# A change to a kernel

A Trainium2 kernel in raw Bass for eight cores. Each change is traced through the code before it is run; then its result is given, and at the end why.

## The inputs

The reference program's inputs, by name, type and shape, before any split over the cores:

~~~text
L0_attn_hidden_states: float32 [8, 2048, 2048]
L0_attn_slope_rate: float32 [16, 1, 1]
L0_attn_w_qkv: float32 [6144, 2048]
L0_attn_w_gate: float32 [2048, 2048]
L0_attn_w_out: float32 [2048, 2048]
L0_attn_norm_w: float32 [2048]
L0_ffn_pweight: float32 [2048, 2048, 4]
L0_ffn_nweight: float32 [2048, 2048, 4]
L0_ffn_exps: float32 [4]
L0_ffn_bexps: float32 [4]
L0_ffn_mask_weight: float32 [4]
L0_ffn_scale: float32 [1]
L0_ffn_pbias: float32 [2048, 4]
L0_ffn_nbias: float32 [2048, 4]
L0_ffn_biasscale: float32 [1]
~~~

## The kernel

This version passes the check below. Parts that the changes do not touch are left out, as marked.

~~~python
import contextlib
import numpy as np
import concourse.bass as bass
import concourse.mybir as mybir
from concourse.bass_utils import run_bass_kernel_spmd
F32 = mybir.dt.float32
BF16 = mybir.dt.bfloat16
I32 = mybir.dt.int32
AF = mybir.ActivationFunctionType
ALU = mybir.AluOpType
NCORES = 8
T = 2048
D = 2048
NH = 16
HD = 128
NTT = T // 128
NFC = D // 128
NTG = T // 512
NBITS = 4
NW = 5
NX = 5
NHEADG = NH * 16
NG = NFC * NTG
_CO = {}
_off = 0
for _name, _w in [("id", 128), ("rampq", 128), ("idx", 128), ("tri", 128), ("rampk", 1),
                  ("slope", NH), ("pb2", NH * NBITS), ("nb2", NH * NBITS), ("exps", NBITS),
                  ("mw", NBITS), ("bexps", NBITS), ("scale", 1), ("bscale", 1)]:
# ... lines 29 to 75 stand in the diff
        order[G + 2].append(("wc", u, 0))
        order[G + 3].append(("wc", u, 1))
    for g in range(NTG):
        order[NHEADG + 6].append(("rb", g, 0))
    return order, pieces
def build_program():
    nc = bass.Bass("TRN2", target_bir_lowering=False)
    def din(name, shape):
# ... lines 84 to 90 stand in the diff
    normw_ap = din("normw", (128, NH))
    outT_ap = nc.dram_tensor("outT", [D, T], F32, kind="ExternalOutput").ap()
    wffn_dram = nc.dram_tensor("wffn_scr", [NFC, 128, NFC * 128], BF16, kind="Internal").ap()
    es = contextlib.ExitStack()
    def sb(stack, name, shape, dtype):
        return stack.enter_context(nc.sbuf_tensor(name, list(shape), dtype))
    def ps(name):
        return es.enter_context(nc.psum_tensor(name, [128, 512], F32))
    pP = [ps(f"pP{i}") for i in range(3)]
    pTR = es.enter_context(nc.psum_tensor("pTR", [128, 1024], BF16))
    pKV = ps("pKV")
    pSC = ps("pSC")
    pO = ps("pO")
    pSS = ps("pSS")
    pX = [pO[:].bitcast(BF16), pSS[:].bitcast(BF16)]
    pRB = [pKV, pSC, pO, pKV]
    id_bf = sb(es, "id_bf", (128, 128), BF16)
    ones_w = sb(es, "ones_w", (128, 224), BF16)
    biasW = sb(es, "biasW", (128, NFC), F32)
    normw = sb(es, "normw_sb", (128, NH), F32)
    kdec = sb(es, "kdec", (128, NH), F32)
    bd = sb(es, "bd", (128, NH), F32)
# ... lines 113 to 149 stand in the diff
    sT = [sb(esH, f"sT{i}", (128, 512), BF16) for i in range(2)]
    kv_f = sb(esH, "kv_f", (128, 512), F32)
    sq = [sb(esH, f"sq{i}", (128, 512), BF16) for i in range(2)]
    esH.close()
    esD = contextlib.ExitStack()
    xT_fc = [sb(esD, f"xT_fc{i}", (128, T), F32) for i in range(2)]
    g_t = [sb(esD, f"g_t{i}", (128, 512), BF16) for i in range(2 * NTG)]
# ... lines 157 to 160 left out
    rsq_rep = sb(esD, "rsq_rep", (128, T), F32)
    s1 = [sb(esD, f"s1_{i}", (128, 512), F32) for i in range(2)]
    outb = [sb(esD, f"outb{i}", (128, 512), F32) for i in range(4)]
    esD.close()
    def cc(name):
        a, b = _CO[name]
        return csb[:, a:b]
    semstack = contextlib.ExitStack()
    def sem(name):
# ... lines 170 to 175 stand in the diff
    d_pn = [sem(f"d_pn{i}") for i in range(2)]
    d_wst = [sem(f"d_wst{i}") for i in range(2)]
    d_xT = [sem(f"d_xT{i}") for i in range(2)]
    d_out = [sem(f"d_out{i}") for i in range(4)]
    pe_x = sem("pe_x")
    pe_proj = sem("pe_proj")
    pe_tr = sem("pe_tr")
    pe_kv = sem("pe_kv")
    pe_sc = sem("pe_sc")
    pe_o = sem("pe_o")
    pe_ss = sem("pe_ss")
    pe_rb = sem("pe_rb")
    v_own = sem("v_own")
    v_id = sem("v_id")
# ... lines 190 to 195 stand in the diff
    v_kvb = sem("v_kvb")
    v_sT = sem("v_sT")
    v_q = sem("v_q")
    v_gate = sem("v_gate")
    v_og = sem("v_og")
    v_w = sem("v_w")
    v_ry = sem("v_ry")
    v_rsq = sem("v_rsq")
# ... lines 204 to 209 stand in the diff
    a_xev = sem("a_xev")
    a_proj = sem("a_proj")
    a_sq = sem("a_sq")
    a_pn = sem("a_pn")
    a_rb = sem("a_rb")
    a_rt = sem("a_rt")
    order, pieces = make_order()
# ... lines 217 to 234 stand in the diff
            if tt > 0:
                e.wait_ge(a_xev, 2 * tt)
            for half in range(2):
                for s in range(8):
                    fc = half * 8 + s
# ... lines 240 to 272 stand in the diff
                    j = 4 * c + i
                    r = e.matmul(pSC[:, i * 128:(i + 1) * 128], k_dim[:, j * 128:(j + 1) * 128],
                                 q_dim[:, j * 128:(j + 1) * 128], start=True, stop=True)
                r.then_inc(pe_sc, 1)
            elif kind == "o":
                e.wait_ge(v_q, 4 * h + c + 1)
                if h == 0 and c >= 2:
                    e.wait_ge(v_kvb, c + 1)
                if 4 * h + c > 0:
                    e.wait_ge(v_og, 4 * h + c)
                for i in range(4):
                    j = 4 * c + i
# ... lines 285 to 291 stand in the diff
                e.wait_ge(a_sq, 4 * h + c + 1)
# ... lines 293 to 330 stand in the diff
                    if a == 0:
                        e.wait_ge(v_rsq, 1)
                    if a == 3:
                        e.wait_ge(a_rb, 1)
                    e.matmul(pRB[a][:], sel_f[:, a * 128:(a + 1) * 128], rv[:],
                             start=True, stop=True).then_inc(pe_rb, 1)
    def vector_program(e):
        own = [0]
        def mark(i):
            own[0] += 1
            i.then_inc(v_own, 1)
        def settle():
            e.wait_ge(v_own, own[0])
        def token_stats(tt):
            e.wait_ge(d_x[tt % NX], 16 * (tt // NX + 1))
            for p in range(4):
                i = e.bn_stats(out=bns[:, tt * 24 + 6 * p:tt * 24 + 6 * p + 6],
# ... lines 348 to 376 stand in the diff
                            scalar1=mv[:, 2 * tt:2 * tt + 1], scalar2=r_c[:, tt:tt + 1],
# ... lines 378 to 393 stand in the diff
                    e.wait_ge(v_kvb, n)
                last = 3 if c < 3 else 2
                for i in range(last + 1):
                    if c == 0 and i == 0:
                        r = e.tensor_copy(out=kv_f[:, 0:128], in_=pKV[:, 0:128])
                    else:
                        p = (i + 3) % 4
                        if i > 0:
                            settle()
# ... lines 403 to 413 left out
            elif kind == "sc":
                e.wait_ge(pe_sc, n + 1)
                e.tensor_tensor(out=sT[c % 2][:].rearrange("p (j m) -> p j m", m=128),
                                in0=pSC[:].rearrange("p (j m) -> p j m", m=128),
                                in1=mask_all[:, h * 128:(h + 1) * 128].unsqueeze(1).broadcast_to(
                                    [128, 4, 128]), op=ALU.mult).then_inc(v_sT, 1)
                qv = q_dim[:, c * 512:(c + 1) * 512].rearrange("p (j m) -> p j m", m=128)
                e.tensor_tensor(out=qv, in0=qv,
                                in1=qdec_all[:, h * 128:(h + 1) * 128].unsqueeze(1).broadcast_to(
                                    [128, 4, 128]), op=ALU.mult).then_inc(v_q, 1)
            elif kind == "o":
                e.wait_ge(a_sq, n + 1)
                e.wait_ge(v_gate, n + 1)
                e.scalar_tensor_tensor(out=O_sb[:, h * T + c * 512:h * T + (c + 1) * 512], in0=pO[:],
                                       scalar=normw[:, h:h + 1], in1=gate[:, c * 512:(c + 1) * 512],
                                       op0=ALU.mult, op1=ALU.mult).then_inc(v_og, 1)
        def weight_piece(u, part):
            b = u % 2
            if part == 0:
                e.wait_ge(a_pn, 2 * u + 2)
                mark(e.tensor_sub(out=pnr[b][:, 0:2048], in0=pnr[b][:, 0:2048],
                                  in1=pnr[b][:, 2048:4096]))
                settle()
                mark(e.tensor_scalar_mul(out=wacc[:], in0=pnr[b][:, 0:512], scalar1=cpos[:, 0:1]))
                settle()
                mark(e.scalar_tensor_tensor(out=wacc[:], in0=pnr[b][:, 512:1024], scalar=cpos[:, 1:2],
                                            in1=wacc[:], op0=ALU.mult, op1=ALU.add))
                return
            settle()
            mark(e.scalar_tensor_tensor(out=wacc[:], in0=pnr[b][:, 1024:1536], scalar=cpos[:, 2:3],
                                        in1=wacc[:], op0=ALU.mult, op1=ALU.add))
            settle()
            if u >= 2:
# ... lines 447 to 459 stand in the diff
        settle()
        mark(e.tensor_scalar_mul(out=bacc[:], in0=btr[:, 0, :], scalar1=bx[:, 0:1]))
        for n in range(1, NBITS):
            settle()
            mark(e.scalar_tensor_tensor(out=bacc[:], in0=btr[:, n, :], scalar=bx[:, n:n + 1],
                                        in1=bacc[:], op0=ALU.mult, op1=ALU.add))
# ... lines 466 to 508 stand in the diff
                    if fc == 0:
                        e.wait_ge(a_rb, tg + 1)
                    e.tensor_tensor(out=s1[par][:], in0=pP[G % 3][:],
                                    in1=rsq_rep[:, tg * 512:(tg + 1) * 512],
                                    op=ALU.mult).then_inc(v_mulr, 1)
                    e.wait_ge(v_mulr, gi + 1)
                    e.wait_ge(a_proj, NHEADG + gi + 1)
                    e.tensor_tensor(out=s1[par][:], in0=s1[par][:], in1=g_t[gi % 8][:],
                                    op=ALU.mult).then_inc(v_mulg, 1)
                    e.wait_ge(v_mulg, gi + 1)
                    if tg == 0:
                        e.wait_ge(d_xT[fc % 2], 16 * (fc // 2 + 1))
                    if gi >= 4:
                        e.wait_ge(d_out[ob], 16 * (gi // 4))
                    e.tensor_tensor(out=outb[ob][:], in0=s1[par][:],
# ... lines 524 to 530 stand in the diff
                    e.wait_ge(pe_o, 4 * NH)
                    mark(e.memset(sel_f[:], 0.0))
                    settle()
                    for g in range(NTG):
                        e.memset(sel_f[32 * g:32 * g + 1, g * 128:(g + 1) * 128], 1.0)
                    e.tensor_scalar(out=ry[:], in0=pSS[:], scalar1=1.0 / D, scalar2=1e-6,
                                    op0=ALU.mult, op1=ALU.add).then_inc(v_ry, 1)
                    e.wait_ge(a_rt, 1)
                    mark(e.reciprocal(out=rv[:], in_=rt[:]))
                    settle()
                    mark(e.tensor_mul(out=rt[:], in0=rv[:], in1=rv[:]))
                    settle()
                    mark(e.tensor_mul(out=rt[:], in0=rt[:], in1=ry[:]))
                    settle()
                    mark(e.tensor_scalar(out=rt[:], in0=rt[:], scalar1=-0.5, scalar2=1.5,
# ... lines 546 to 553 stand in the diff
            for kind, a, b in order[G]:
                if kind == "wc":
                    weight_piece(a, b)
    def scalar_program(e):
        def x_evict(tt):
            xv = xnT[:].rearrange("p (c t) -> p c t", t=T)
            for half in range(2):
                e.wait_ge(pe_x, 2 * tt + half + 1)
                e.copy(out=xv[:, half * 8:(half + 1) * 8, tt * 128:(tt + 1) * 128],
                       in_=pX[half].rearrange("p (s t) -> p s t", t=128)).then_inc(a_xev, 1)
        e.wait_ge(v_ramp, 1)
        for h in range(NH):
            e.activation(out=qdec_all[:, h * 128:(h + 1) * 128], in_=cc("rampq"), func=AF.Exp,
                         scale=nslope[:, h:h + 1])
            e.activation(out=mask_all[:, h * 128:(h + 1) * 128], in_=cc("idx"), func=AF.Exp,
                         scale=nslope[:, h:h + 1])
        e.activation(out=kdec[:], in_=krel[:], func=AF.Exp, scale=-1.0)
        e.activation(out=bd[:], in_=cc("slope"), func=AF.Exp, scale=-128.0).then_inc(a_dec, 1)
# ... lines 572 to 605 stand in the diff
                elif kind == "o":
                    n = 4 * a + b
                    e.wait_ge(pe_o, n + 1)
                    if n >= 2:
                        e.wait_ge(pe_ss, n - 1)
                    e.activation(out=sq[b % 2][:], in_=pO[:], func=AF.Square).then_inc(a_sq, 1)
                elif kind == "ss" and a == NH - 1 and b == 3:
                    e.wait_ge(v_ry, 1)
                    e.activation(out=rt[:], in_=ry[:], func=AF.Sqrt).then_inc(a_rt, 1)
                elif kind == "wt":
                    if b == 0:
                        e.wait_ge(d_pn[a % 2], 16 * (a // 2 + 1))
                    half = pnr[a % 2][:, b * 2048:(b + 1) * 2048]
                    e.activation(out=half, in_=half, func=AF.Tanh, scale=0.5).then_inc(a_pn, 1)
                elif kind == "rb":
                    e.wait_ge(pe_rb, a + 1)
                    e.copy(out=rsq_rep[:, a * 512:(a + 1) * 512], in_=pRB[a][:]).then_inc(a_rb, 1)
    def sync_program(e):
        def spill(u):
            e.wait_ge(v_w, u + 1)
# ... lines 626 to 633 stand in the diff
        def load_xT(fc):
            e.dma_start(out=xT_fc[fc % 2][:],
                        in_=xT_ap[fc * 128:(fc + 1) * 128, :]).then_inc(d_xT[fc % 2], 16)
        e.dma_start(out=csb[:], in_=consts_ap).then_inc(d_cst, 16)
        for tt in range(NTT):
            if tt >= NX:
                e.wait_ge(v_xn, tt - NX + 1)
            e.dma_start(out=xtile[tt % NX][:],
                        in_=x_ap[tt * 128:(tt + 1) * 128, :]).then_inc(d_x[tt % NX], 16)
            if tt == 3:
                e.dma_start(out=normw[:], in_=normw_ap).then_inc(d_nw, 16)
# ... lines 645 to 653 stand in the diff
        for fc in range(NFC):
            for tg in range(NTG):
                gi = 4 * fc + tg
                e.wait_ge(v_fin, gi + 1)
                e.dma_start(out=outT_ap[fc * 128:(fc + 1) * 128, tg * 512:(tg + 1) * 512],
                            in_=outb[gi % 4][:]).then_inc(d_out[gi % 4], 16)
            if fc + 2 < NFC:
                load_xT(fc + 2)
            if fc + 3 < NFC:
                load_ffn(fc + 3)
        for i in range(4):
# ... lines 665 to 684 stand in the diff
                    load_piece(u + 2)
    with nc.Block() as block:
        @block.tensor
        def _(e):
            tensor_program(e)
        @block.vector
        def _(e):
            vector_program(e)
        @block.scalar
        def _(e):
            scalar_program(e)
        @block.sync
        def _(e):
            sync_program(e)
        @block.gpsimd
        def _(e):
# ... lines 701 to 704 left out
def host_inputs(inputs):
    def arr(name):
        return np.asarray(inputs[name], dtype=np.float32)
    x = arr("L0_attn_hidden_states")
    slope = arr("L0_attn_slope_rate").reshape(NH)
    w_qkv = arr("L0_attn_w_qkv").reshape(NH, 3, HD, NFC, 128)
    w_gate = arr("L0_attn_w_gate").reshape(NH, 1, HD, NFC, 128)
# ... lines 712 to 715 left out
    C = np.ascontiguousarray
# ... lines 717 to 720 left out
    p = np.arange(128, dtype=np.float32).reshape(128, 1)
    m = np.arange(128, dtype=np.float32).reshape(1, 128)
    setc("id", np.eye(128, dtype=np.float32))
    setc("rampq", m + 1.0)
    setc("idx", np.maximum(m - p, 0.0))
    setc("tri", (m >= p).astype(np.float32))
    setc("rampk", 127.0 - p)
    setc("slope", slope.reshape(1, NH))
    setc("pb2", arr("L0_ffn_pbias").reshape(NH, 128, NBITS).transpose(1, 0, 2).reshape(128, NH * NBITS))
    setc("nb2", arr("L0_ffn_nbias").reshape(NH, 128, NBITS).transpose(1, 0, 2).reshape(128, NH * NBITS))
    setc("exps", arr("L0_ffn_exps").reshape(1, NBITS))
    setc("mw", arr("L0_ffn_mask_weight").reshape(1, NBITS))
# ... lines 733 to 745 stand in the diff
        "normw": C(norm_w.reshape(NH, 128).T),
    }
    in_maps = []
    for c in range(NCORES):
        im = dict(shared)
        im["x"] = C(x[c])
        im["xT"] = C(x[c].T)
        in_maps.append(im)
# ... lines 754 to 760 left out
~~~

## The check

Each version is built for the chip and then run in the instruction-level simulator with its race detector on. The run must end, and the outputs must be finite and agree with the reference within bounds. A version can fail by a data race, a semaphore race, a deadlock, NaN or inf, wrong values, a read of memory that it has not written, or a refusal by the build. The simulator fills memory that was never written with NaN and refuses most reads of bytes that still belong to an earlier tile.

## Change 1, to the kernel above

~~~diff
--- before.py
+++ after.py
@@ -29,47 +29,71 @@
     _CO[_name] = (_off, _off + _w)
     _off += _w
 CW = _off
-def head_group(G):
-    h, s = G // 16, G % 16
-    return (h, s // 4, s % 4) if h else (0, s % 4, s // 4)
-def group_of(h, sel, tg):
-    return 16 * h + 4 * sel + tg if h else 4 * tg + sel
-def slab_done(w):
-    return 13 + w if w < 4 else 4 * (w + 1)
-def out_slab(w):
-    b = w - 64
-    if b == 0 or (b % 2 == 1 and b < 31):
-        return ("F", (b + 1) // 2)
-    return ("O", 15 if b == 31 else b // 2 - 1)
-def out_group(G):
-    kind, fc = out_slab(G // 4)
-    return (kind, fc, G % 4)
-def ffn_slab(fc):
-    return 64 + max(2 * fc - 1, 0)
+def make_groups():
+    groups = []
+    for tg in range(NTG):
+        groups += [("v", 0, 4 * tg + i) for i in range(4)]
+        groups += [(kind, 0, tg) for kind in ("k", "q", "gate")]
+    for h in range(1, NH):
+        groups += [("k", h, tg) for tg in range(NTG)]
+        if h % 4 == 0:
+            groups += [("v", h, tt) for tt in range(NTT)]
+        groups += [(kind, h, tg) for kind in ("q", "gate") for tg in range(NTG)]
+    groups += [("F", 0, tg) for tg in range(NTG)]
+    for fc in range(NFC):
+        if fc + 1 < NFC:
+            groups += [("F", fc + 1, tg) for tg in range(NTG)]
+        groups += [("O", fc, tg) for tg in range(NTG)]
+    return groups
+GROUPS = make_groups()
+INDEX = {g: G for G, g in enumerate(GROUPS)}
+def make_slabs():
+    slabs = []
+    for kind, h, i in GROUPS:
+        if i == 0:
+            if kind != "v":
+                slabs.append((kind, h, 0, INDEX[kind, h, NTG - 1]))
+            elif h > 0:
+                slabs += [("v", h, part, INDEX["v", h, NTT - 1]) for part in range(4)]
+    return slabs
+SLABS = make_slabs()
+SLAB_OF = {slab[:3]: w for w, slab in enumerate(SLABS)}
+BASE = [0 if h == 0 else INDEX["k", h, 0] for h in range(NH)]
 def is_ffn(w):
-    return w >= 64 and out_slab(w)[0] == "F"
+    return SLABS[w][0] == "F"
 def nth_in_slot(w):
     return sum(1 for v in range(w % NW, w + 1, NW) if is_ffn(v) == is_ffn(w))
 def make_order():
-    order = {G: [] for G in range(NHEADG + 8 * NFC)}
-    for G in range(12):
-        order[G].append(("x", G + 4, 0))
+    order = {G: [] for G in range(len(GROUPS))}
+    for tt in range(2, NTT):
+        order[INDEX["v", 0, tt] - 2].append(("x", tt, 0))
     place = []
     for h in range(NH):
-        b = 16 * h
         if h == 0:
-            at = dict(k=(6, 14), v=(7, 15), kv=(9, 10, 16, 17), sc=(9, 10, 13, 15),
-                      o=(12, 13, 18, 19), ss=(14, 15, 20, 21))
+            at = dict(k=(13, 27), kv=(15, 16, 28, 29), sc=(16, 17, 25, 29), o=(23, 24, 30, 31),
+                      ss=(25, 26, 32, 33))
+        elif h % 4 == 0:
+            at = dict(k=(2, 4), kv=(10, 14, 18, 22), sc=(23, 24, 25, 26), o=(25, 26, 27, 28),
+                      ss=(27, 28, 29, 30))
         else:
-            at = dict(k=(2, 4), v=(6, 8), kv=(9, 10, 11, 12), sc=(11, 12, 13, 14),
-                      o=(13, 14, 15, 16), ss=(15, 16, 17, 18))
-        for rank, kind in enumerate(("k", "v", "kv", "o", "sc", "ss")):
+            at = dict(k=(2, 4), kv=(5, 6, 7, 8), sc=(7, 8, 9, 10), o=(9, 10, 11, 12),
+                      ss=(11, 12, 13, 14))
+        for rank, kind in enumerate(("k", "kv", "o", "sc", "ss")):
             for c, s in enumerate(at[kind]):
-                place.append((b + s, rank, h, c, kind))
+                place.append((BASE[h] + s, rank, h, c, kind))
     for G, _, h, c, kind in sorted(place):
         order[G].append((kind, h, c))
-    pieces = [16 * h + s for h in range(1, NH) for s in (-3, 0, 3, 6)][1:]
-    pieces = sorted(pieces + [16 * h + 10 for h in (2, 5, 8, 11, 14)])
+    pieces = []
+    for h in range(1, NH):
+        if h == 1:
+            starts = (1, 4)
+        elif h % 4 == 0:
+            starts = (-4, -1, 2, 5, 8, 11, 14, 17)
+        elif h in (2, 6, 9, 11, 14):
+            starts = (-4, -1, 2, 5)
+        else:
+            starts = (-4, -1, 2)
+        pieces += [BASE[h] + s for s in starts]
     for u, G in enumerate(pieces):
         order[G].append(("wt", u, 0))
         order[G + 1].append(("wt", u, 1))
@@ -84,7 +108,8 @@
         return nc.dram_tensor(name, list(shape), F32, kind="ExternalInput").ap()
     x_ap = din("x", (T, D))
     xT_ap = din("xT", (D, T))
-    wproj_ap = din("wproj", (NH, 4, 128, NFC * 128))
+    wproj_ap = din("wproj", (NH, 3, 128, NFC * 128))
+    wv_ap = din("wv", (NH // 4, 4, 128, NFC * 128))
     wout_ap = din("wout", (NFC, 128, NH * 128))
     pn_ap = din("pn", (NFC, 4, 128, 4096))
     consts_ap = din("consts", (128, CW))
@@ -113,37 +138,35 @@
     cpos = sb(es, "cpos", (128, NBITS), F32)
     xnT = sb(es, "xnT", (128, NFC * T), BF16)
     wsl = [sb(es, f"wsl{i}", (128, NFC * 128), BF16) for i in range(NW)]
+    csb = sb(es, "csb", (128, CW), F32)
+    nslope = sb(es, "nslope", (128, NH), F32)
+    krel = sb(es, "krel", (128, NH), F32)
+    sgm = sb(es, "sgm", (128, NBITS), F32)
+    btmp = sb(es, "btmp", (128, NH * NBITS), F32)
+    bcnt = sb(es, "bcnt", (128, NFC), F32)
+    bacc = sb(es, "bacc", (128, NFC), F32)
+    babs = sb(es, "babs", (128, NFC), F32)
+    bsgn = sb(es, "bsgn", (128, NFC), F32)
+    mv = sb(es, "mv", (128, NTT * 2), F32)
+    y_c = sb(es, "y_c", (128, NTT), F32)
+    r_c = sb(es, "r_c", (128, NTT), F32)
+    t_c = sb(es, "t_c", (128, NTT), F32)
     esA = contextlib.ExitStack()
-    sb(esA, "hole0", (128, 2048), BF16)
-    csb = sb(esA, "csb", (128, CW), F32)
-    nslope = sb(esA, "nslope", (128, NH), F32)
-    krel = sb(esA, "krel", (128, NH), F32)
-    sgm = sb(esA, "sgm", (128, NBITS), F32)
-    btmp = sb(esA, "btmp", (128, NH * NBITS), F32)
-    bcnt = sb(esA, "bcnt", (128, NFC), F32)
-    bacc = sb(esA, "bacc", (128, NFC), F32)
-    babs = sb(esA, "babs", (128, NFC), F32)
-    bsgn = sb(esA, "bsgn", (128, NFC), F32)
-    bns = sb(esA, "bns", (128, NTT * 24), F32)
-    mv = sb(esA, "mv", (128, NTT * 2), F32)
-    y_c = sb(esA, "y_c", (128, NTT), F32)
-    h_c = sb(esA, "h_c", (128, NTT), I32)
-    r_c = sb(esA, "r_c", (128, NTT), F32)
-    t_c = sb(esA, "t_c", (128, NTT), F32)
+    sb(esA, "heads0to3", (128, 4 * T), BF16)
     xtile = [sb(esA, f"xtile{i}", (128, D), F32) for i in range(NX)]
     xntok = [sb(esA, f"xntok{i}", (128, D), BF16) for i in range(2)]
     esA.close()
     O_sb = sb(es, "O_sb", (128, NH * T), BF16)
-    v_dim = O_sb[:, 15 * T:16 * T]
     esH = contextlib.ExitStack()
     pnr = [sb(esH, f"pnr{i}", (128, 4096), BF16) for i in range(2)]
+    wv0 = [pnr[i // 2][:, (i % 2) * 2048:(i % 2 + 1) * 2048] for i in range(4)]
     wst = [sb(esH, f"wst{i}", (128, 512), BF16) for i in range(2)]
     wacc = sb(esH, "wacc", (128, 512), F32)
+    bns = wacc[:, 0:NTT * 24]
     k_td = sb(esH, "k_td", (128, T), BF16)
     k_dim = sb(esH, "k_dim", (128, T), BF16)
     q_dim = sb(esH, "q_dim", (128, T), BF16)
     gate = sb(esH, "gate", (128, T), BF16)
-    v_tok = sb(esH, "v_tok", (128, T), BF16)
     kv_bf = sb(esH, "kv_bf", (128, T), BF16)
     qdec_all = sb(esH, "qdec_all", (128, NH * 128), BF16)
     mask_all = sb(esH, "mask_all", (128, NH * 128), BF16)
@@ -170,6 +193,7 @@
         return semstack.enter_context(nc.semaphore(name))
     d_cst = sem("d_cst")
     d_nw = sem("d_nw")
+    d_v0 = sem("d_v0")
     d_x = [sem(f"d_x{i}") for i in range(NX)]
     d_w = [sem(f"d_w{i}") for i in range(NW)]
     d_wf = [sem(f"d_wf{i}") for i in range(NW)]
@@ -190,6 +214,7 @@
     v_ramp = sem("v_ramp")
     v_clip = sem("v_clip")
     v_bias = sem("v_bias")
+    v_mv = sem("v_mv")
     v_xn = sem("v_xn")
     v_tr = sem("v_tr")
     v_kv = sem("v_kv")
@@ -204,6 +229,8 @@
     v_mulr = sem("v_mulr")
     v_mulg = sem("v_mulg")
     v_fin = sem("v_fin")
+    g_own = sem("g_own")
+    g_rstd = sem("g_rstd")
     a_dec = sem("a_dec")
     a_sgm = sem("a_sgm")
     a_bias = sem("a_bias")
@@ -217,18 +244,20 @@
     def ones_at(g):
         return ones_w[:, 96 - 32 * g:224 - 32 * g]
     def wait_bank(e, G):
-        if G >= NHEADG:
-            kind, fc, tg = out_group(G)
-            if kind == "F":
-                e.wait_ge(a_proj, NHEADG + 4 * fc + tg + 1)
-            else:
-                e.wait_ge(v_mulr, 4 * fc + tg + 1)
-            return
-        h, sel, tg = head_group(G)
-        if sel == 3:
-            e.wait_ge(v_gate, 4 * h + tg + 1)
+        kind, a, b = GROUPS[G]
+        if kind == "gate":
+            e.wait_ge(v_gate, 4 * a + b + 1)
+        elif kind == "F":
+            e.wait_ge(a_proj, NHEADG + 4 * a + b + 1)
+        elif kind == "O":
+            e.wait_ge(v_mulr, 4 * a + b + 1)
         else:
             e.wait_ge(a_proj, G + 1)
+    def wait_slab(e, w):
+        if is_ffn(w):
+            e.wait_ge(d_wf[w % NW], 16 * nth_in_slot(w))
+        else:
+            e.wait_ge(d_w[w % NW], 16 * nth_in_slot(w))
     def tensor_program(e):
         def x_transposes(tt):
             e.wait_ge(v_xn, tt + 1)
@@ -240,33 +269,26 @@
                     i = e.transpose(pX[half][:, s * 128:(s + 1) * 128],
                                     xntok[tt % 2][:, fc * 128:(fc + 1) * 128], id_bf[:])
                 i.then_inc(pe_x, 1)
-        def head_transposes(kind, h, half):
-            sel = 0 if kind == "k" else 1
-            if h:
-                n = 4 * h + 2 * sel + half
-            else:
-                n = 2 * half + sel
-            e.wait_ge(a_proj, group_of(h, sel, 2 * half + 1) + 1)
-            if n > 0:
-                e.wait_ge(v_tr, n)
-            src = k_dim if kind == "k" else v_dim
+        def head_transposes(h, half):
+            e.wait_ge(a_proj, INDEX["k", h, 2 * half + 1] + 1)
+            if 2 * h + half > 0:
+                e.wait_ge(v_tr, 2 * h + half)
             for s in range(8):
                 c = (half * 8 + s) * 128
-                i = e.transpose(pTR[:, s * 128:(s + 1) * 128], src[:, c:c + 128], id_bf[:])
+                i = e.transpose(pTR[:, s * 128:(s + 1) * 128], k_dim[:, c:c + 128], id_bf[:])
             i.then_inc(pe_tr, 1)
         def attention(kind, h, c):
+            vt = h * T
             if kind == "kv":
-                e.wait_ge(v_tr, 4 * h + ((2, 2, 4, 4) if h == 0 else (3, 3, 4, 4))[c])
+                e.wait_ge(v_tr, 2 * h + 1 + c // 2)
                 if 4 * h + c > 0:
                     e.wait_ge(v_kv, 4 * h + c)
                 for i in range(4):
                     j = 4 * c + i
                     r = e.matmul(pKV[:, i * 128:(i + 1) * 128], k_td[:, j * 128:(j + 1) * 128],
-                                 v_tok[:, j * 128:(j + 1) * 128], start=True, stop=True)
+                                 O_sb[:, vt + j * 128:vt + (j + 1) * 128], start=True, stop=True)
                 r.then_inc(pe_kv, 1)
             elif kind == "sc":
-                if h == 0 and c == 3:
-                    e.wait_ge(a_proj, 15)
                 if 4 * h + c > 0:
                     e.wait_ge(v_sT, 4 * h + c)
                 for i in range(4):
@@ -285,7 +307,8 @@
                     if j > 0:
                         e.matmul(pO[:, i * 128:(i + 1) * 128], kv_bf[:, (j - 1) * 128:j * 128],
                                  q_dim[:, j * 128:(j + 1) * 128], start=True, stop=False)
-                    r = e.matmul(pO[:, i * 128:(i + 1) * 128], v_tok[:, j * 128:(j + 1) * 128],
+                    r = e.matmul(pO[:, i * 128:(i + 1) * 128],
+                                 O_sb[:, vt + j * 128:vt + (j + 1) * 128],
                                  sT[c % 2][:, i * 128:(i + 1) * 128], start=(j == 0), stop=True)
                 r.then_inc(pe_o, 1)
             else:
@@ -293,38 +316,45 @@
                 e.matmul(pSS[:], ones_at(c), sq[c % 2][:], start=(h == 0 and c == 0),
                          stop=(h == NH - 1 and c == 3)).then_inc(pe_ss, 1)
         e.wait_ge(v_id, 1)
-        for tt in range(4):
-            x_transposes(tt)
-        for G in range(NHEADG + 8 * NFC):
-            if G < NHEADG:
-                h, sel, tg = head_group(G)
-                w, first = 4 * h + sel, (tg == 0)
-                if h == 0 and sel == 0:
-                    e.wait_ge(a_xev, 8 * (tg + 1))
-                rhs = xnT
+        x_transposes(0)
+        x_transposes(1)
+        for G, (kind, a, b) in enumerate(GROUPS):
+            if kind == "v":
+                if a == 0:
+                    e.wait_ge(a_xev, 2 * (b + 1))
+                    if b == 0:
+                        e.wait_ge(d_v0, 64)
+                    slabs = wv0
+                else:
+                    w = SLAB_OF["v", a, 0]
+                    if b == 0:
+                        for part in range(4):
+                            wait_slab(e, w + part)
+                    slabs = [wsl[(w + part) % NW] for part in range(4)]
             else:
-                kind, fc, tg = out_group(G)
-                w, first = G // 4, (tg == 0)
-                rhs = xnT if kind == "F" else O_sb
-                if kind == "O" and fc == 0 and first:
+                w = SLAB_OF[kind, a, 0]
+                rhs = O_sb if kind == "O" else xnT
+                if kind == "O" and a == 0 and b == 0:
                     e.wait_ge(v_og, 4 * NH)
-            if first:
-                if is_ffn(w):
-                    e.wait_ge(d_wf[w % NW], 16 * nth_in_slot(w))
-                else:
-                    e.wait_ge(d_w[w % NW], 16 * nth_in_slot(w))
+                if b == 0:
+                    wait_slab(e, w)
             if G >= 3:
                 wait_bank(e, G - 3)
             for c in range(NFC):
-                i = e.matmul(pP[G % 3][:], wsl[w % NW][:, c * 128:(c + 1) * 128],
-                             rhs[:, c * T + tg * 512:c * T + tg * 512 + 512],
-                             start=(c == 0), stop=(c == NFC - 1))
+                if kind == "v":
+                    i = e.matmul(pP[G % 3][:], xnT[:, c * T + b * 128:c * T + (b + 1) * 128],
+                                 slabs[c // 4][:, (c % 4) * 512:(c % 4 + 1) * 512],
+                                 start=(c == 0), stop=(c == NFC - 1))
+                else:
+                    i = e.matmul(pP[G % 3][:], wsl[w % NW][:, c * 128:(c + 1) * 128],
+                                 rhs[:, c * T + b * 512:c * T + (b + 1) * 512],
+                                 start=(c == 0), stop=(c == NFC - 1))
             i.then_inc(pe_proj, 1)
             for kind, a, b in order[G]:
                 if kind == "x":
                     x_transposes(a)
-                elif kind in ("k", "v"):
-                    head_transposes(kind, a, b)
+                elif kind == "k":
+                    head_transposes(a, b)
                 elif kind in ("kv", "sc", "o", "ss"):
                     attention(kind, a, b)
                 elif kind == "rb":
@@ -348,29 +378,10 @@
                                in_=xtile[tt % NX][:, p * 512:(p + 1) * 512])
             mark(i)
             settle()
-            mark(e.bn_aggr(out=mv[:, 2 * tt:2 * tt + 2], in_=bns[:, tt * 24:tt * 24 + 24]))
-        def token_rstd(t0, n):
-            c = slice(t0, t0 + n)
-            var = mv[:, 2 * t0:2 * (t0 + n)].rearrange("p (t k) -> p t k", k=2)[:, :, 1]
-            settle()
-            mark(e.tensor_single_scalar(out=y_c[:, c], in_=var, scalar=1e-5, op=ALU.add))
-            settle()
-            mark(e.tensor_single_scalar(out=h_c[:, c], in_=y_c[:, c].bitcast(I32), scalar=1,
-                                        op=ALU.logical_shift_right))
-            settle()
-            mark(e.tensor_scalar(out=r_c[:, c].bitcast(I32), in0=h_c[:, c], scalar1=-1.0,
-                                 scalar2=1597463007.0, op0=ALU.mult, op1=ALU.add))
-            for k in range(4):
-                settle()
-                mark(e.tensor_mul(out=t_c[:, c], in0=r_c[:, c], in1=r_c[:, c]))
-                settle()
-                mark(e.scalar_tensor_tensor(out=t_c[:, c], in0=t_c[:, c], scalar=-0.5, in1=y_c[:, c],
-                                            op0=ALU.mult, op1=ALU.mult))
-                settle()
-                mark(e.scalar_tensor_tensor(out=r_c[:, c], in0=t_c[:, c], scalar=1.5, in1=r_c[:, c],
-                                            op0=ALU.add, op1=ALU.mult))
-            settle()
+            e.bn_aggr(out=mv[:, 2 * tt:2 * tt + 2],
+                      in_=bns[:, tt * 24:tt * 24 + 24]).then_inc(v_mv, 1)
         def token_norm(tt):
+            e.wait_ge(g_rstd, tt + 1)
             if tt >= 2:
                 e.wait_ge(pe_x, 2 * (tt - 1))
             e.tensor_scalar(out=xntok[tt % 2][:], in0=xtile[tt % NX][:],
@@ -378,16 +389,10 @@
                             op0=ALU.subtract, op1=ALU.mult).then_inc(v_xn, 1)
         def attention(kind, h, c):
             n = 4 * h + c
-            if kind in ("k", "v"):
-                half = c
-                nth = (4 * h + (2 if kind == "v" else 0) + half) if h else 2 * half + (kind == "v")
-                e.wait_ge(pe_tr, nth + 1)
-                cols = slice(half * 1024, (half + 1) * 1024)
-                if kind == "k":
-                    i = e.tensor_scalar_mul(out=k_td[:, cols], in0=pTR[:], scalar1=kdec[:, h:h + 1])
-                else:
-                    i = e.tensor_copy(out=v_tok[:, cols], in_=pTR[:])
-                i.then_inc(v_tr, 1)
+            if kind == "k":
+                e.wait_ge(pe_tr, 2 * h + c + 1)
+                e.tensor_scalar_mul(out=k_td[:, c * 1024:(c + 1) * 1024], in0=pTR[:],
+                                    scalar1=kdec[:, h:h + 1]).then_inc(v_tr, 1)
             elif kind == "kv":
                 e.wait_ge(pe_kv, n + 1)
                 if n > 0:
@@ -447,13 +452,39 @@
                 e.wait_ge(d_wst[b], 16 * (u // 2))
             e.scalar_tensor_tensor(out=wst[b][:], in0=pnr[b][:, 1536:2048], scalar=cpos[:, 3:4],
                                    in1=wacc[:], op0=ALU.mult, op1=ALU.add).then_inc(v_w, 1)
+        def bias_counts():
+            e.wait_ge(a_bias, 2)
+            mark(e.tensor_single_scalar(out=bcnt[:], in_=babs[:], scalar=0.5, op=ALU.is_ge))
+            for k in range(1, 15):
+                settle()
+                mark(e.scalar_tensor_tensor(out=bcnt[:], in0=babs[:], scalar=k + 0.5, in1=bcnt[:],
+                                            op0=ALU.is_ge, op1=ALU.add))
+            settle()
+            mark(e.tensor_mul(out=bcnt[:], in0=bcnt[:], in1=bsgn[:]))
+            settle()
+            e.tensor_scalar(out=biasW[:], in0=bcnt[:], scalar1=1.0 / 15.0, scalar2=cc("bscale"),
+                            op0=ALU.mult, op1=ALU.mult).then_inc(v_bias, 1)
+        def piece_factors():
+            e.wait_ge(a_sgm, 1)
+            mark(e.tensor_scalar(out=sgm[:], in0=sgm[:], scalar1=0.5, scalar2=0.5,
+                                 op0=ALU.mult, op1=ALU.add))
+            settle()
+            mark(e.tensor_mul(out=cpos[:], in0=sgm[:], in1=cc("exps")))
+            settle()
+            mark(e.tensor_scalar(out=cpos[:], in0=cpos[:], scalar1=cc("scale"), scalar2=0.5,
+                                 op0=ALU.mult, op1=ALU.mult))
+        def cut_masks(h0, h1):
+            e.wait_ge(a_dec, 1)
+            mv3 = mask_all[:, h0 * 128:h1 * 128].rearrange("p (h m) -> p h m", m=128)
+            mark(e.tensor_tensor(out=mv3, in0=mv3, in1=cc("tri").unsqueeze(1).broadcast_to(
+                [128, h1 - h0, 128]), op=ALU.mult))
         e.wait_ge(d_cst, 16)
+        e.tensor_scalar_mul(out=krel[:], in0=cc("slope"), scalar1=cc("rampk"))
+        e.tensor_scalar_mul(out=nslope[:], in0=cc("slope"), scalar1=-1.0).then_inc(v_ramp, 1)
         e.tensor_copy(out=id_bf[:], in_=cc("id")).then_inc(v_id, 1)
         mark(e.memset(ones_w[:], 0.0))
         settle()
         e.memset(ones_w[:, 96:128], 1.0)
-        e.tensor_scalar_mul(out=krel[:], in0=cc("slope"), scalar1=cc("rampk"))
-        e.tensor_scalar_mul(out=nslope[:], in0=cc("slope"), scalar1=-1.0).then_inc(v_ramp, 1)
         mark(e.tensor_sub(out=btmp[:], in0=cc("pb2"), in1=cc("nb2")))
         btr = btmp[:].rearrange("p (g n) -> p n g", n=NBITS)
         bx = cc("bexps")
@@ -466,43 +497,29 @@
         settle()
         e.tensor_scalar(out=bacc[:], in0=bacc[:], scalar1=1.0, scalar2=-1.0,
                         op0=ALU.min, op1=ALU.max).then_inc(v_clip, 1)
-        e.wait_ge(a_bias, 2)
-        mark(e.tensor_single_scalar(out=bcnt[:], in_=babs[:], scalar=0.5, op=ALU.is_ge))
-        for k in range(1, 15):
-            settle()
-            mark(e.scalar_tensor_tensor(out=bcnt[:], in0=babs[:], scalar=k + 0.5, in1=bcnt[:],
-                                        op0=ALU.is_ge, op1=ALU.add))
-        settle()
-        mark(e.tensor_mul(out=bcnt[:], in0=bcnt[:], in1=bsgn[:]))
-        settle()
-        e.tensor_scalar(out=biasW[:], in0=bcnt[:], scalar1=1.0 / 15.0, scalar2=cc("bscale"),
-                        op0=ALU.mult, op1=ALU.mult).then_inc(v_bias, 1)
-        e.wait_ge(a_sgm, 1)
-        mark(e.tensor_mul(out=cpos[:], in0=sgm[:], in1=cc("exps")))
-        settle()
-        mark(e.tensor_scalar(out=cpos[:], in0=cpos[:], scalar1=cc("scale"), scalar2=0.5,
-                             op0=ALU.mult, op1=ALU.mult))
-        e.wait_ge(a_dec, 1)
-        mv3 = mask_all[:].rearrange("p (h m) -> p h m", m=128)
-        mark(e.tensor_tensor(out=mv3, in0=mv3, in1=cc("tri").unsqueeze(1).broadcast_to([128, NH, 128]),
-                             op=ALU.mult))
-        settle()
+        token_stats(0)
         for tt in range(4):
-            token_stats(tt)
-            token_rstd(tt, 1)
+            token_stats(tt + 1)
             token_norm(tt)
-        e.wait_ge(d_nw, 16)
-        for G in range(NHEADG + 8 * NFC):
-            if G < 12 and G % 2 == 0:
-                token_stats(G + 4)
-                token_stats(G + 5)
-                token_rstd(G + 4, 2)
-                token_norm(G + 4)
-            elif G < 12:
-                token_norm(G + 4)
-            if G >= NHEADG:
-                kind, fc, tg = out_group(G)
-                if kind == "O":
+        for G, (group, ga, gb) in enumerate(GROUPS):
+            for kind, tt, _ in order[G]:
+                if kind == "x":
+                    if tt + 3 < NTT:
+                        token_stats(tt + 3)
+                    if tt + 2 < NTT:
+                        token_norm(tt + 2)
+            if G == 14:
+                cut_masks(0, 1)
+            if G == 22:
+                e.wait_ge(d_nw, 16)
+            if G == 27:
+                cut_masks(1, NH)
+                piece_factors()
+            if G == BASE[4] + 6:
+                bias_counts()
+            if group == "O":
+                fc, tg = ga, gb
+                if True:
                     gi = 4 * fc + tg
                     par, ob = gi % 2, gi % 4
                     e.wait_ge(pe_proj, G + 1)
@@ -524,7 +541,7 @@
                                     in1=xT_fc[fc % 2][:, tg * 512:(tg + 1) * 512],
                                     op=ALU.add).then_inc(v_fin, 1)
             for kind, a, b in order[G]:
-                if kind in ("k", "v", "kv", "sc", "o"):
+                if kind in ("k", "kv", "sc", "o"):
                     attention(kind, a, b)
                 elif kind == "ss" and a == NH - 1 and b == 3:
                     e.wait_ge(pe_ss, 4 * NH)
@@ -546,8 +563,8 @@
                                          op0=ALU.mult, op1=ALU.add))
                     settle()
                     e.tensor_mul(out=rv[:], in0=rv[:], in1=rt[:]).then_inc(v_rsq, 1)
-            if G < NHEADG and head_group(G)[1] == 3:
-                h, _, tg = head_group(G)
+            if group == "gate":
+                tg = gb
                 e.wait_ge(a_proj, G + 1)
                 e.tensor_scalar(out=gate[:, tg * 512:(tg + 1) * 512], in0=pP[G % 3][:], scalar1=0.5,
                                 scalar2=0.5, op0=ALU.mult, op1=ALU.add).then_inc(v_gate, 1)
@@ -572,34 +589,38 @@
         e.wait_ge(v_clip, 1)
         e.activation(out=babs[:], in_=bacc[:], func=AF.Abs, scale=15.0).then_inc(a_bias, 1)
         e.activation(out=bsgn[:], in_=bacc[:], func=AF.Sign).then_inc(a_bias, 1)
-        e.activation(out=sgm[:], in_=cc("mw"), func=AF.Sigmoid).then_inc(a_sgm, 1)
-        for tt in range(4):
-            x_evict(tt)
-        e.wait_ge(v_bias, 1)
-        for G in range(NHEADG + 8 * NFC):
-            if G < NHEADG:
-                h, sel, tg = head_group(G)
-                cols = slice(tg * 512, (tg + 1) * 512)
+        x_evict(0)
+        x_evict(1)
+        for G, (group, ga, gb) in enumerate(GROUPS):
+            if group in ("k", "q"):
                 e.wait_ge(pe_proj, G + 1)
-                if sel == 3:
-                    i = e.activation(out=pP[G % 3][:], in_=pP[G % 3][:], func=AF.Tanh, scale=0.5)
-                else:
-                    dst = (k_dim, v_dim, q_dim)[sel]
-                    i = e.activation(out=dst[:, cols], in_=pP[G % 3][:], func=AF.Silu)
-                i.then_inc(a_proj, 1)
-            else:
-                kind, fc, tg = out_group(G)
-                if kind == "F":
-                    gi = 4 * fc + tg
-                    e.wait_ge(pe_proj, G + 1)
-                    if gi == 0:
-                        e.wait_ge(v_w, 64)
-                        e.wait_ge(d_wst[0], 16 * 32)
-                        e.wait_ge(d_wst[1], 16 * 32)
-                    if fc > 1:
-                        e.wait_ge(v_mulg, gi - 7)
-                    e.activation(out=g_t[gi % 8][:], in_=pP[G % 3][:], func=AF.Silu,
-                                 bias=biasW[:, fc:fc + 1]).then_inc(a_proj, 1)
+                dst = k_dim if group == "k" else q_dim
+                e.activation(out=dst[:, gb * 512:(gb + 1) * 512], in_=pP[G % 3][:],
+                             func=AF.Silu).then_inc(a_proj, 1)
+            elif group == "v":
+                e.wait_ge(pe_proj, G + 1)
+                dst = O_sb[:, ga * T:(ga + 4) * T].rearrange("p (h t) -> p h t", t=T)
+                e.activation(out=dst[:, :, gb * 128:(gb + 1) * 128],
+                             in_=pP[G % 3][:].rearrange("p (h d) -> p h d", d=128),
+                             func=AF.Silu).then_inc(a_proj, 1)
+            elif group == "gate":
+                e.wait_ge(pe_proj, G + 1)
+                e.activation(out=pP[G % 3][:], in_=pP[G % 3][:], func=AF.Tanh,
+                             scale=0.5).then_inc(a_proj, 1)
+            elif group == "F":
+                gi = 4 * ga + gb
+                e.wait_ge(pe_proj, G + 1)
+                if gi == 0:
+                    e.wait_ge(v_bias, 1)
+                    e.wait_ge(v_w, 64)
+                    e.wait_ge(d_wst[0], 16 * 32)
+                    e.wait_ge(d_wst[1], 16 * 32)
+                if ga > 1:
+                    e.wait_ge(v_mulg, gi - 7)
+                e.activation(out=g_t[gi % 8][:], in_=pP[G % 3][:], func=AF.Silu,
+                             bias=biasW[:, ga:ga + 1]).then_inc(a_proj, 1)
+            if G == 26:
+                e.activation(out=sgm[:], in_=cc("mw"), func=AF.Tanh, scale=0.5).then_inc(a_sgm, 1)
             for kind, a, b in order[G]:
                 if kind == "x":
                     x_evict(a)
@@ -626,8 +647,8 @@
             e.dma_start(out=wffn_dram[u // 4, :, (u % 4) * 512:(u % 4) * 512 + 512],
                         in_=wst[u % 2][:]).then_inc(d_wst[u % 2], 16)
         def load_ffn(fc):
-            w = ffn_slab(fc)
-            e.wait_ge(pe_proj, slab_done(w - NW))
+            w = SLAB_OF["F", fc, 0]
+            e.wait_ge(pe_proj, SLABS[w - NW][3] + 1)
             e.wait_ge(d_wst[1], 16 * min(32, 2 * fc + 2))
             e.wait_ge(d_wst[0], 16 * min(32, 2 * fc + 2))
             e.dma_start(out=wsl[w % NW][:], in_=wffn_dram[fc]).then_inc(d_wf[w % NW], 16)
@@ -645,9 +666,10 @@
         for u in range(61):
             spill(u)
         load_ffn(0)
-        for u in range(61, 64):
-            spill(u)
+        spill(61)
         load_ffn(1)
+        spill(62)
+        spill(63)
         load_xT(0)
         load_xT(1)
         load_ffn(2)
@@ -665,20 +687,58 @@
             e.wait_ge(d_out[i], 16 * (NG // 4))
     def gpsimd_program(e):
         def load_slab(w):
-            src = wproj_ap[w // 4, w % 4] if w < 64 else wout_ap[out_slab(w)[1]]
+            kind, a, part, _ = SLABS[w]
+            if kind == "v":
+                src = wv_ap[a // 4, part]
+            elif kind == "O":
+                src = wout_ap[a]
+            else:
+                src = wproj_ap[a, ("k", "q", "gate").index(kind)]
             e.dma_start(out=wsl[w % NW][:], in_=src).then_inc(d_w[w % NW], 16)
         def load_piece(u):
             e.dma_start(out=pnr[u % 2][:], in_=pn_ap[u // 4, u % 4]).then_inc(d_pn[u % 2], 16)
-        for w in range(NW):
-            load_slab(w)
-        e.wait_ge(a_xev, 32)
-        load_piece(0)
-        load_piece(1)
-        for G in range(NHEADG + 8 * NFC):
-            for w in range(NW, 96):
-                if slab_done(w - NW) == G + 1 and not is_ffn(w):
+        own = [0]
+        def mark(i):
+            own[0] += 1
+            i.then_inc(g_own, 1)
+        def settle():
+            e.wait_ge(g_own, own[0])
+        def token_rstd(tt):
+            c = slice(tt, tt + 1)
+            e.wait_ge(v_mv, tt + 1)
+            mark(e.tensor_scalar(out=y_c[:, c], in0=mv[:, 2 * tt + 1:2 * tt + 2], scalar1=1e-5,
+                                 scalar2=None, op0=ALU.add))
+            settle()
+            mark(e.tensor_scalar(out=r_c[:, c].bitcast(I32), in0=y_c[:, c].bitcast(I32), scalar1=-0.5,
+                                 scalar2=1597463007.0, op0=ALU.mult, op1=ALU.add))
+            for k in range(3):
+                settle()
+                mark(e.tensor_mul(out=t_c[:, c], in0=r_c[:, c], in1=r_c[:, c]))
+                settle()
+                mark(e.tensor_mul(out=t_c[:, c], in0=t_c[:, c], in1=y_c[:, c]))
+                settle()
+                mark(e.tensor_scalar(out=t_c[:, c], in0=t_c[:, c], scalar1=-0.5, scalar2=1.5,
+                                     op0=ALU.mult, op1=ALU.add))
+                settle()
+                i = e.tensor_mul(out=r_c[:, c], in0=r_c[:, c], in1=t_c[:, c])
+                if k < 2:
+                    mark(i)
+            i.then_inc(g_rstd, 1)
+        for part in range(4):
+            e.dma_start(out=wv0[part], in_=wv_ap[0, part]).then_inc(d_v0, 16)
+        for tt in range(NTT):
+            token_rstd(tt)
+            if tt < NW:
+                load_slab(tt)
+        for G in range(len(GROUPS)):
+            for w in range(NW, len(SLABS)):
+                if SLABS[w - NW][3] == G and not is_ffn(w):
                     e.wait_ge(pe_proj, G + 1)
                     load_slab(w)
+            if G == INDEX["v", 0, NTT - 1]:
+                e.wait_ge(pe_proj, G + 1)
+                load_piece(0)
+                load_piece(1)
             for kind, u, part in order[G]:
                 if kind == "wc" and part == 1 and u + 2 < 64:
                     e.wait_ge(v_w, u + 1)
@@ -733,13 +793,16 @@
     setc("bexps", arr("L0_ffn_bexps").reshape(1, NBITS))
     setc("scale", arr("L0_ffn_scale").reshape(1, 1))
     setc("bscale", arr("L0_ffn_biasscale").reshape(1, 1))
-    w4 = np.concatenate([w_qkv[:, 1:3], w_qkv[:, 0:1], w_gate], axis=1)
-    wproj = C(w4.transpose(0, 1, 4, 3, 2)).reshape(NH, 4, 128, NFC * 128)
+    w4 = np.concatenate([w_qkv[:, 1:2], w_qkv[:, 0:1], w_gate], axis=1)
+    wproj = C(w4.transpose(0, 1, 4, 3, 2)).reshape(NH, 3, 128, NFC * 128)
+    wv = w_qkv[:, 2].reshape(4, 4, HD, 4, 4, 128)
+    wv = C(wv.transpose(0, 3, 5, 4, 1, 2)).reshape(4, 4, 128, NFC * 128)
     wout = C(w_out.reshape(NFC, 128, NH, 128).transpose(0, 3, 2, 1)).reshape(NFC, 128, NH * 128)
     pn = np.stack([pweight, nweight]).reshape(2, NFC, 128, 4, 4, 128, NBITS)
     pn = C(pn.transpose(1, 3, 5, 0, 6, 4, 2)).reshape(NFC, 4, 128, 4096)
     shared = {
         "wproj": wproj,
+        "wv": wv,
         "wout": wout,
         "pn": pn,
         "consts": consts,
~~~

### Trace

1. Diff, hunk by hunk.
- Schedule tables: `GROUPS`, `INDEX`, `SLABS`, `BASE` replace the group formulas; `order` and `pieces` are rebuilt.
- DRAM: `wproj` has 3 slabs a head, and `wv` is new.
- SBUF: `csb` and the small tiles move to `es`; `heads0to3` is a hole; `wv0` aliases `pnr`; `bns` aliases `wacc`; `v_tok` and `v_dim` go, with V kept in `O_sb`.
- Semaphores: `d_v0`, `v_mv`, `g_own`, `g_rstd`.
- PE: `wait_bank`, `wait_slab`, transposes of k only, V projected token-major, two x tiles ahead instead of four.
- DVE: statistics rearranged, bias counts, factors and mask cuts moved.
- ACT: V goes to `O_sb` through a strided view; `sgm` by Tanh.
- sync: spill and `load_ffn` order. GpSimd: `wv0` loads, `token_rstd`, slab loads by `SLABS`.
- Host: `wv` is packed.

2. Group counts. Head 0 has 4*(4+3) = 28 groups. Heads 1 to 15 have 12 each, 180, and heads 4, 8 and 12 add 16 each, 48. The sum is 256, so `NHEADG = NH * 16` still holds. The pieces are 2 + 3*8 + 5*4 + 6*3 = 64, as `v_w` 64 demands; the last starts at 246, with `wc` at 248 and 249. `rb` at 262 follows the last `ss` at 244 + 14 = 258.

3. Space. `esA` is 16 + 40 + 8 = 64 KiB, exactly `O_sb`. The tiles moved to `es` are 2684 + 64 + 64 + 16 + 256 + 4*64 + 128 + 3*64 = 3660 bytes. `v_tok` gives back 4096. The high point falls by 436 bytes before padding, so space closes.

4. Do the overlays meet live bytes? V of heads 0 to 3 goes into columns 0 to 4T, the hole, while `xtile` is live. V of head 4 at G = 68 comes long after tile 15. `bns` is 384 of the 512 columns of `wacc`; its first reuse is in a piece from G = 31, after DVE has waited `g_rstd` 16 for tile 15. `wv0` is last read at G = 24, and GpSimd waits `pe_proj` 25 before `load_piece(0)`. All close. With `v_tok` gone, the phase-D tiles shift: `rsq_rep` covers `gate` and `kv_bf`, `s1` covers `qdec_all`, and `outb` covers `mask_all`, `sT` and `kv_f`. Their writes follow `v_rsq` or the O groups, after the last attention work.

5. Does `token_rstd` work on GpSimd? All operands are in SBUF. GpSimd waits `v_mv`, then settles on `g_own` between its steps; the last multiply increments `g_rstd`, once per tile. The fp32 conversion of the bit pattern only coarsens the seed, and three Newton steps reduce a seed error of a few percent far below bf16. DVE waits `g_rstd` tt+1 before reading `r_c`. It closes.

6. Do the x tiles flow? DVE does stats 0 to 4 and norms 0 to 3 up front; norm(3) waits `pe_x` 4, supplied by `x_transposes(0)` and `(1)`. At `("x", 2)`, G = 0, DVE does stats(5) and norm(4), which waits `pe_x` 6 from PE's G = 0. All 16 tiles are covered. No cycle appears.

7. Head 0 attention inputs. V indices are 7*tg + i, so v 12 to 15 are at 21 to 24. k transposes at 13 wait `a_proj` 12, covering k tg 0 and 1, V tiles 0 to 7 and `kdec`. `sc` c = 1 at 17 reads q tg 1, group 12; PE's bank wait there is on group 14. `sc` c = 3 at 29 has a bank wait on group 26, which is q tg 3. `kv` c = 2 waits `v_tr` 2, behind `a_proj` 26. `cut_masks(0, 1)` at 14 is settled inside `kv` at 15, before `sc` at 16. These close.

8. Does V survive until it is read? O overwrites V of the same head at chunk c in DVE's "o", behind `a_sq`, hence `pe_o`. `kv` c is issued earlier on PE (28 before 30 for c = 2), and the Trainium skill's tensor-engine page says matmuls complete in program order. It closes.

9. The shared PSUM banks: `pX = [pO[:].bitcast(BF16), pSS[:].bitcast(BF16)]`. Are the x tiles evicted before attention takes `pO` and `pSS`? The new placement is `order[INDEX["v", 0, tt] - 2].append(("x", tt, 0))`, so tile 15 is transposed at G = 24 - 2 = 22. At PE's G = 22 the transposes of tile 15 fill `pX[0]` (`pO`) and then `pX[1]`, raising `pe_x` to 31 and 32. ACT at G = 22 evicts them, raising `a_xev` to 31 and 32.

10. The first attention write to `pO` is `o` of head 0, c = 0, at G = 23, from `o=(23, 24, 30, 31)`. PE's waits between are:
- Group 23 is v tile 14: `e.wait_ge(a_xev, 2 * (b + 1))` is 30, tile 14 and not tile 15.
- The bank wait is on group 20, gate tg 2: `v_gate` 3, behind `a_proj` 21, which ACT raised before it reached G = 22.
- In `o`: `v_q` 1. DVE raised it in `sc` at G = 16, on inputs from before tile 15's eviction. `c >= 2` skips `v_kvb`, and `4 * h + c > 0` skips `v_og`.
None of these follows ACT's copy out of `pX[0]` for tile 15. The wait for `a_xev` 32 is at group 24, v tile 15, after this write.

11. Could another chain order them? An ACT event after that copy would have to be `a_xev` 31 or `a_proj` 24 or more. PE first meets one of these at G = 24. DVE gives PE only `v_q` 1 and `v_gate` 3 here, both earlier. So PE's matmul into `pO[:, 0:128]` and ACT's read of the same bank are unordered. The earlier schedule ended its x tiles at G = 11, with `o` at 12, where group 12 started with `a_xev` 8*(3+1) = 32; the new one puts `o` one group too early. The sixteen matmuls of group 23 make a real overlap unlikely, but time is not an ordering. The skill's PSUM page also makes a write and a read by two engines in one bank a collision.

12. `o` c = 1 at 24 and `ss` at 25 come after `a_xev` 32, so `pSS` closes. Reuse by head 1 closes too: `k_dim` tg 3 is rewritten behind `pe_proj` 32, after `sc` at 29, and `q_dim` from group 32, after `o` at 31.

13. Slabs. The first five loads are k0, q0, gate0, k1, q1; w = 5 follows `pe_proj` 26, after k0's last use. F0 is slab 60, waiting on slab 55, q of head 14, done at 239; no spill waits on something behind it. No deadlock appears.

14. Weighing: buffers, counts and values close, and one pair is unordered on every schedule: ACT's eviction of x tile 15 from `pO` against PE's first `o` matmul at G = 23. A detector that works from semaphore order reports it; one that needs overlap in time might miss it. The forecast is a data race.

Verdict before the run: it fails with a data race (chance of passing: 14 in 100).

### Result

The version failed with a data race.

~~~text
PsumBankConflict: PSUM bank conflict (core 0): PE WRITE(pO) and the earlier Activation READ(pO) both use PSUM bank 6, partitions 0-31, and nothing orders them: the earlier instruction is Activation instruction #90 and engine PE is only synchronized with Activation instructions through #88.
Prior Instruction I-11615 : ACT TensorCopy out=[dt.bfloat16@xnT_set+1920:[[32768, 128], [2048, 8], [1, 128]]] in=[dt.bfloat16@pO_set:[[1024, 128], [1, 1024]]]  update:S[a_xev]++1
Current Instruction I-788 :  PE Matmult out=[dt.float32@pO_set:[[512, 128], [1, 128]]] in=[dt.bfloat16@sT0_set:[[512, 128], [1, 128]], dt.bfloat16@O_sb_set:[[32768, 128], [1, 128]]] start_tensor_calc=True stop_tensor_calc=True tile_size=(128, 128) tile_position=(0, 0) 
~~~

## Trying a fix

Steps 9 to 11 found this. Activation #90, writing `xnT` at offset 1920, is tile 15's first eviction from `pO`; PE's `o` matmul follows only #88, tile 14's second eviction. PE needs `a_xev` 32 before the first `o`; a wait there keeps the schedule.

~~~diff
--- before.py
+++ after.py
@@ -299,4 +299,6 @@
             elif kind == "o":
                 e.wait_ge(v_q, 4 * h + c + 1)
+                if h == 0 and c == 0:
+                    e.wait_ge(a_xev, 2 * NTT)
                 if h == 0 and c >= 2:
                     e.wait_ge(v_kvb, c + 1)
~~~

The wait puts PE's first `pO` write after both evictions of tile 15. ACT performs them at G = 22, on `pe_x` 31 and 32, which PE has already issued at its own G = 22, so no cycle forms. `pSS` and every later `o` follow in PE order. No count or space changes. The remaining risk is a fault hidden until now in the integer seed on GpSimd, the new V layout or the moved phase-D tiles. Chance of passing: 85 in 100.

The patched version passed the check.

The passing run confirms that the added wait closes the race, and it shows no second fault that the check sees; the patched version was not run on a chip. The patch cures the fault, with one count more than needed. "PE needs `a_xev` 32" is false: 31 already follows the `pO` eviction, and 32 also waits for `pSS`. Moving that `o` to G = 24 is another place, not run.

## Why change 1 failed

A PSUM bank reached through an alias still has one set of users: an engine may write it only behind a count that is raised by the other engine's last read of the same partitions there, or that is ordered after that read. Group 12's start wait, `a_xev` 32, gave the kernel above that count; change 1 put the first `o` behind group 23's, which is only 30. The rule comes from the message and the Trainium skill's PSUM page, by which the chip does not arbitrate. A chip has no ordering here either; whether the sixteen matmuls of group 23 always outlast the copy is not run.

The trace in hindsight. The forecast was right, and steps 9 to 11 decided it.

Step 13 holds in "F0 is slab 60, waiting on slab 55, q of head 14". Recounted: 45 slabs of k, q and gate plus 3 for head 0 make 48, and three V sets add 12, so F0 is 60. Slabs 57 to 59 are head 15 and 54 to 56 head 14, so slab 55 is q of head 14, and 239 is its last group.

The phase-D overlay in step 4 leans on tile declarations left out of the diff. The patched version settles the space, overlay, reciprocal-root and slab doubts for the simulator only.

To carry over. When a schedule moves the last use of a PSUM bank by one engine close to another engine's first write through an alias, list the counts the writer has waited for and check that one of them follows that last read.
